# A change to a kernel

A Trainium2 kernel in raw Bass for eight cores. Each change is traced through the code before it is run; then its result is given, and at the end why.

## The inputs

From the reference program:

~~~python
kernel_name = 'mk_seq_preln_d2_jaxref_1024_bb2b7e'
~~~

The reference program's inputs, by name, type and shape, before any split over the cores:

~~~text
L0_attn_x: float32 [8, 2048, 1024]
L0_attn_Wz: float32 [1024, 1024]
L0_attn_bz: float32 [1024]
L0_attn_Wh: float32 [1024, 1024]
L0_attn_bh: float32 [1024]
L0_attn_gamma: float32 [1024]
L0_attn_beta: float32 [1024]
L0_ffn_W_fc: float32 [4096, 1024]
L0_ffn_b_fc: float32 [4096]
L0_ffn_A_fc: float32 [16, 1024]
L0_ffn_B_fc: float32 [4096, 16]
L0_ffn_W_proj: float32 [1024, 4096]
L0_ffn_b_proj: float32 [1024]
L0_ffn_A_proj: float32 [16, 4096]
L0_ffn_B_proj: float32 [1024, 16]
L1_attn_time_decay: float32 [1024]
L1_attn_time_first: float32 [1024]
L1_attn_time_mix_k: float32 [1, 1, 1024]
L1_attn_time_mix_v: float32 [1, 1, 1024]
L1_attn_time_mix_r: float32 [1, 1, 1024]
L1_attn_Wk: float32 [1024, 1024]
L1_attn_Wv: float32 [1024, 1024]
L1_attn_Wr: float32 [1024, 1024]
L1_attn_Wo: float32 [1024, 1024]
L1_ffn_weight: float32 [1024, 1024]
L1_ffn_aux_weight1: float32 [1024, 1024]
L1_ffn_aux_weight2: float32 [1024, 1024]
L1_ffn_bias: float32 [1024]
~~~

## The kernel

This version passes the check below. Parts that the changes do not touch are left out, as marked.

~~~python
import numpy as np
import concourse.bass as bass
import concourse.mybir as mybir
from concourse.bass_utils import run_bass_kernel_spmd
F32 = mybir.dt.float32
BF16 = mybir.dt.bfloat16
AF = mybir.ActivationFunctionType
OP = mybir.AluOpType
AX = mybir.AxisListType
P = 128
D = 1024
KT = 8
N = 512
NT = 4
T = N * NT
LN_EPS = 1e-5
MAGIC = 12582912.0
R_LOW = 40.0
KB = 1024
STEPS = 14
LNEXP = "natural_log_exp_and_others"
SIGM = "sigmoid_and_others"
GELU = "gelu_and_others"
NO = (0,) * STEPS
HALF = (slice(0, 4), slice(4, 8))
LN1_AT = {0: {1: range(0, 4), 2: range(4, 8)}, 1: {3: range(0, 4), 4: range(4, 8)}, 2: {5: range(0, 4), 6: range(4, 8)}}
ROW1_AT = {0: 3, 1: 5, 2: 7}
NORM1_AT = {0: {4: (0,), 5: (1,), 6: (2,), 7: (3,)}, 1: {6: (0,), 7: (1,), 8: (2,), 9: (3,)}, 2: {8: (0, 1), 9: (2,), 10: (3,)}}
HS_LATE = {6: range(0, 4), 7: range(4, 7)}
# ... lines 30 to 36 stand in the diff
FFCAP = {1: (0,) * 12 + (2, 2), 2: (1,) * 8 + (3,) * 6, 3: (1, 2) * 4 + (3,) * 6}
POST_Q, POST_F = 2, 3
FC_IN_L = (("fc", 24), ("fc", 25))
WO_AHEAD, WO_IN_F = 6, (0, 1, 2, 6, 7)
def group(i):
    hf, r = divmod(i, 24)
    if r < 16:
        return "fc", hf, 16 * hf + r, 8 * hf + r // 4
    return "pr", hf, r - 16, 8 * hf + 4 + (r - 16) // 2
def plan():
    quant, ff, n, i, step = {}, {}, 0, 0, 0
    while n < 64 or i < 48:
        t, s = divmod(step, STEPS) if step < NT * STEPS else (NT, step - NT * STEPS)
        q = QUANT.get(t, NO)[s] if t < NT else POST_Q
        f = FFCAP.get(t, NO)[s] if t < NT else POST_F
        before = i
        quant[t, s], ff[t, s] = [], []
        while q and n < 64 and (n < 12 or before > max(k for k in range(48) if group(k)[3] == n // 4 - 3)):
            quant[t, s].append(n)
            n, q = n + 1, q - 1
        have = n if t == NT else n - len(quant[t, s])
        while f and i < 48 and 4 * group(i)[3] + 3 < have and (i % 24 < 16 or before >= i - i % 24 + 16):
            ff[t, s].append(i)
            i, f = i + 1, f - 1
        step += 1
    return quant, ff, max(s for t, s in ff if t == NT) + 1
def max_of(c):
    w, r = divmod(c, 32)
    return (r // 16) * 8 + 4 * w + (r % 16) // 4, r % 4
def quant_buf(n):
    return n % 2 if n < Q_EARLY else (n - Q_EARLY) % 4
# ... lines 68 to 81 left out
    def at(self, *key):
        return self.sem, (self.known[key] if self.known is not None else self.by)
# ... lines 84 to 89 left out
    def wait_ge(self, sem, val):
        if self.met.get(sem.name, 0) < val:
            self.e.wait_ge(sem, val)
            self.met[sem.name] = val
class Ring:
    def __init__(self, banks):
        self.free = [(b, None) for b in banks]
        self.bank = {}
    def take(self, *key):
        b, before = self.free.pop(0)
        self.bank[key] = b
        return b, before
    def give(self, *key):
        self.free.append((self.bank[key], key))
def program(nc, known):
# ... lines 105 to 126 left out
    def at(name, off, shape, dt):
        return nc.alloc_sbuf_tensor_at(name, shape, dt, offset=base + off)
# ... lines 129 to 185 left out
    tw, vw, sw, gw, yw = Gate(te), Gate(ve), Gate(se), Gate(ge), Gate(sy)
# ... lines 187 to 206 left out
    RED, MXALL, QSC = ev("reduced"), ev("max_all"), ev("scale")
    G_, U_, SC = ev("gate_g"), ev("gate_u"), ev("scan_h")
# ... lines 209 to 211 left out
    XSUB, XH = ev("x1_sub"), ev("x1_hat")
# ... lines 213 to 236 left out
    L, F = Ring((0, 1, 2, 3)), Ring((6, 7))
    emptied = {"z": GC, "h": G_, "comp": CE, "lora": QW, "scale": QSC, "fc": HMD, "pr": X2,
               "k": EKD, "v": KVM, "r": ERL, "wo": X3, "last": YO, "mean": ROWA, "sq": VAR}
    quant_at, ff_at, post = plan()
# ... lines 241 to 252 left out
    def ring_of(kind, *key):
        if kind in ("comp", "lora") or kind in ("fc", "pr") and key[0] > 0 and (kind, key[1]) not in FC_IN_L:
            return F
        if kind in ("k", "v", "r") and key == (NT - 1, 0) or kind == "wo" and key[0] == NT - 1 and key[1] in WO_IN_F:
            return F
        return L
# ... lines 259 to 261 left out
    def pe():
        sq = [0, 3]
        turn = [None]
        lora_ring = [F]
        next_tile = []
        def bank(ring, kind, *key):
            b, before = ring.take(kind, *key)
            if before is not None:
                tw.wait_ge(*emptied[before[0]].at(*before[1:]))
            return ps(b)
        def stat(kind, t, kk, vector_sq=False):
            i = sq[0] % sq[1]
            sq[0] += 1
            if kk == 0:
                tw.wait_ge(*CONST.at())
                if kind in ("l3", "l4"):
                    bank(L, "mean", kind, t)
                    bank(L, "sq", kind, t)
                elif (kind, t) != PAIR_ORDER[0]:
                    bk, bt = PAIR_ORDER[PAIR_ORDER.index((kind, t)) - 1]
                    if bk == "h":
                        tw.wait_ge(*HMUL.at(bt, KT - 1))
                    elif bk == "x":
                        tw.wait_ge(*XH.at(bt, 1))
                    elif bt == 0:
                        tw.wait_ge(*XH.at("ln1", 1))
                    else:
                        tw.wait_ge(*ROWA.at("l", bt))
                        tw.wait_ge(*VAR.at("l", bt))
            bs, bq = stat_banks(kind, t)
            tw.wait_ge(*SQ.at(kind, t, kk))
            if vector_sq:
                tw.wait_ge(*SQV.at(kind, t, kk))
            te.matmul(bs, ONES[:], SQC[i][:], start=(kk == 0), stop=(kk == KT - 1))
            te.matmul(bq, ONES[:], SQQ[i][:], start=(kk == 0), stop=(kk == KT - 1)).then_inc(PST.mark(kind, t, kk), 1)
            if kind in ("l3", "l4") and kk == KT - 1:
                L.give("mean", kind, t)
                L.give("sq", kind, t)
        def gate(t, m):
            ms = slice(m % 4 * P, (m % 4 + 1) * P)
            tw.wait_ge(*WZD[m // 4].at())
            b = bank(L, "z", t, m)
            for kk in range(KT):
                if t == 0:
                    tw.wait_ge(*XH.at("ln1", kk // 4))
                else:
                    tw.wait_ge(*XN1.at(t, kk // 2))
                ins = te.matmul(b, WZb[:, m // 4, kk, ms], XB[t % 2][:, kk, :], start=(kk == 0), stop=(kk == KT - 1))
            ins.then_inc(PZ.mark(t, m), 1)
            tw.wait_ge(*WHD[m // 4].at())
            b = bank(L, "h", t, m)
            for kk in range(KT):
                ins = te.matmul(b, WHb[:, m // 4, kk, ms], XB[t % 2][:, kk, :], start=(kk == 0), stop=(kk == KT - 1))
            ins.then_inc(PH.mark(t, m), 1)
            L.give("z", t, m)
            if t == 0 or m > 0:
                L.give("h", t, m)
        def comp(i):
            r, h = (i % 16) // 2, i % 2
            hs = slice(h * N, (h + 1) * N)
            if i < 16:
                tw.wait_ge(*A1D.at())
                tw.wait_ge(*A2D.at())
                lw, rw, c = A1b, A2b, r
            else:
                tw.wait_ge(*W1D[r // 4].at())
                tw.wait_ge(*CE.at(14 + h))
                lw, rw, c = W1b[r // 4], PPb, r % 4
            b = bank(F, "comp", i)
# ... lines 331 to 333 left out
            F.give("comp", i)
        def scale(w):
            tw.wait_ge(*MXC.at(w))
            b = bank(L, "scale", w)
            te.matmul(b[:, 0:1], ONE1[:], MX[0:1, 33:34], start=True, stop=True).then_inc(PSC.mark(w), 1)
            L.give("scale", w)
        def lora(n):
            j, u = divmod(n, 4)
            hf, i = divmod(j, 8)
            if i < 4:
                c = 4 * hf + i
                tw.wait_ge(*LSC.at("fc"))
# ... lines 346 to 352 left out
            else:
                tw.wait_ge(*LSC.at("pr"))
# ... lines 355 to 365 left out
        def ffn_w(g):
            tw.wait_ge(*(QW.at(4 * g + 3, 1) if g < 16 else FPD[g % 3].at(g)))
            return FP[g % 3]
        def fc(t, f):
# ... lines 370 to 372 left out
            tw.wait_ge(*(XH.at(0, 1) if t == 0 else XFD.at(t)))
# ... lines 374 to 381 left out
            if f == 31 and t + 1 < NT:
                stream[turn[0]].append(("xf", t + 1))
        def pr(t, hf, m):
# ... lines 385 to 387 left out
            ring = L if t == 0 else F
            b = bank(ring, "pr", t, hf, m)
            for kk in range(16):
                tw.wait_ge(*HMD.at(t, 16 * hf + kk))
# ... lines 392 to 396 left out
        def give_back(g):
            if 16 <= g + 3 < 16 * NT:
                stream[turn[0]].append(("fp", g + 3))
        def l1_w(n):
            tw.wait_ge(*(LWC if n < 10 else LWD)[n % 3].at(n))
            return LW[n % 3]
        def l1_give(n):
            if 10 <= n + 3 < 12 * NT:
                (stream[turn[0]] if (n + 3) % 12 >= 3 or turn[0] == NT else next_tile).append(("l1", n + 3))
        def kvr(v, m):
            n = 12 * v + m
            w = l1_w(n)[:, 0:3 * D].rearrange("p (k c) -> p k c", k=KT)
            tw.wait_ge(*MIX.at(v, KT - 1, 2))
            for j, (done, kind) in enumerate(((PK, "k"), (PV, "v"), (PR_, "r"))):
                b = bank(L, kind, v, m)
# ... lines 412 to 414 left out
            for kind in "krv":
                L.give(kind, v, m)
            l1_give(n)
        def kvr_begin(v, kks):
            w = l1_w(12 * v)[:, 0:3 * D].rearrange("p (k c) -> p k c", k=KT)
            for kk in kks:
                tw.wait_ge(*MIX.at(v, kk, 2))
                for j, (done, kind) in enumerate(((PK, "k"), (PV, "v"), (PR_, "r"))):
                    b = bank(F, kind, v, 0) if kk == 0 else ps(F.bank[kind, v, 0])
                    ins = te.matmul(b, w[:, kk, j * P:(j + 1) * P], XM[j][:, kk, :], start=(kk == 0), stop=(kk == KT - 1))
                    if kk == KT - 1:
                        ins.then_inc(done.mark(v, 0), 1)
            if kk == KT - 1:
                for kind in "krv":
                    F.give(kind, v, 0)
                l1_give(12 * v)
        def wo(v, m):
# ... lines 432 to 435 left out
            for kk in range(KT):
                tw.wait_ge(*RW.at(v, kk))
# ... lines 438 to 442 left out
        def wo_begin(v):
            for kk in range(KT):
                tw.wait_ge(*RW.at(v, kk))
# ... lines 446 to 455 left out
        def last(v, m):
            n = 12 * v + 10 + m // 4
            w = l1_w(n)[:].rearrange("p (k c) -> p k c", k=KT)
            b = bank(L, "last", v, m)
            for kk in range(KT):
                tw.wait_ge(*X4.at(v, kk // 4))
                ins = te.matmul(b, w[:, kk, (m % 4) * P:(m % 4) * P + P], RWb[:, kk, :], start=(kk == 0), stop=(kk == KT - 1))
            ins.then_inc(PLA.mark(v, m), 1)
            L.give("last", v, m)
            if m % 4 == 3:
                l1_give(n)
        for kk in range(KT):
            stat("l", 0, kk, kk % 2 == 0)
        gate(0, 0)
        ncomp, nfill, nl3, ended = 0, 0, 0, []
        for t in range(NT + 1):
            for s in range(STEPS if t < NT else post):
                turn[0] = (t, s)
                stream[t, s] = []
                quants = list(quant_at[t, s])
                if (t, s) == (2, 0):
                    lora_ring[0] = L
                    L.free += F.free
                    F.free = []
                if t in (2, 3) and s == 11:
                    quants = quants[soon:]
                if quants:
                    lora(quants.pop(0))
                if t < NT and s == 8:
                    stat("h", t, 7)
                if 0 < t < NT and s == 0:
                    L.give("h", t, 0)
                if t < NT and s < 7:
                    gate(t, s + 1)
                if t + 1 < NT and s == 11:
                    gate(t + 1, 0)
                if quants and t < NT and s in (0, 1, 2, 3, 4, 5, 6, 7, 8, 11):
# ... lines 493 to 506 stand in the diff
                    else:
                        pr(0, hf, num)
                        while t == NT and nl3 <= num - 2:
                            stat("l3", 0, nl3)
                            nl3 += 1
                if quants and t < NT:
                    lora(quants.pop(0))
                if t in (2, 3) and s == 10:
                    soon = 3 - len(quant_at[t, 10])
                    for n in quants + quant_at[t, 11][:soon]:
                        lora(n)
                    quants = []
                if t < NT and s == 10:
                    for kk in range(KT):
                        stat("x", t, kk)
                for kk in LN1_AT.get(t, {}).get(s, ()):
                    stat("l", t + 1, kk)
                if t < NT:
                    for kk in HS_AT[t].get(s, ()):
                        stat("h", t, kk)
                for n in quants:
                    lora(n)
                for _ in range(COMP.get(t, NO)[s] if t < NT else 0):
                    comp(ncomp)
                    ncomp += 1
                for _ in range(FILL.get(t, NO)[s] if t < NT else 0):
# ... lines 533 to 538 stand in the diff
            stream[t] = []
            def fcs(a, b):
                for f in range(a, b):
                    fc(t, f)
            def prs(hf, a, b):
                for m in range(a, b):
                    pr(t, hf, m)
                    if hf == 1 and m >= 2:
                        stat("l3", t, m - 2)
            fcs(0, 2)
            stat("l3", v, 6)
            stat("l3", v, 7)
            fcs(2, 16)
            prs(0, 0, 5)
            for m in range(0, KT, 2):
                kvr(v, m)
                kvr(v, m + 1)
                if m > 0:
                    prs(0, 4 + m // 2, 5 + m // 2)
            if t < NT - 1:
                fcs(16, 22)
                for m in range(KT):
                    wo(v, m)
                    if m >= 2:
                        stat("l4", v, m - 2)
                fcs(22, 23)
                stat("l4", v, 6)
                stat("l4", v, 7)
                fcs(23, 32)
                for m in range(KT):
                    last(v, m)
            else:
                fcs(16, 32)
            prs(1, 0, 8)
            stream[t] += next_tile
            next_tile.clear()
        v = NT - 1
        turn[0] = NT
        stream[NT] = []
        for m in range(KT):
            wo(v - 1, m)
            if m == 1:
                stat("l3", v, 6)
                stat("l3", v, 7)
            if m >= 2:
# ... lines 584 to 593 stand in the diff
        for kk in range(4):
            stat("l4", v, kk, kk % 2 == 1)
        for m in range(WO_AHEAD, KT):
            wo(v, m)
        for kk in range(4, KT):
            stat("l4", v, kk, kk % 2 == 1)
        for m in range(KT):
            last(v, m)
    def bank_of(kind, *key):
        return ps((F if (kind,) + key in F.bank else L).bank[(kind,) + key])
    def stat_banks(kind, t):
        if kind in ("l3", "l4"):
            return bank_of("mean", kind, t), bank_of("sq", kind, t)
        return ps(4), ps(5)
    def dve():
        ve.memset(ONES[:], 1.0 / D).then_inc(CONST.mark("ones"), 1)
        ve.memset(ONE1[:], 1.0).then_inc(CONST.mark("one1"), 1)
        ve.memset(CAR[:], 0.0).then_inc(CONST.mark("car"), 1)
        ve.memset(MX[:], 0.0).then_inc(CONST.mark(), 1)
        vw.wait_ge(*SMD.at())
        ve.tensor_scalar(DR[:, 0:8], SM[:, 0:8], -1.0, None, OP.mult).then_inc(DR1.mark("neg"), 1)
        ve.tensor_scalar(DR[:, 8:16], SM[:, 8:16], 0.5, None, OP.add).then_inc(DR1.mark(), 1)
        def var_rows(kind, t):
            bs, bq = stat_banks(kind, t)
            vw.wait_ge(*PST.at(kind, t, KT - 1))
            vw.wait_ge(*ROWA.at(kind, t))
            if kind in ("h", "x") or (kind, t) == ("l", 0):
                ve.tensor_sub(bq, bq, SQT[:]).then_inc(VAR.mark(kind, t), 1)
            else:
                rs = RS[1 if kind == "l4" else 0]
                ve.tensor_sub(rs[:], bq, rs[:]).then_inc(VAR.mark(kind, t), 1)
        def gate(t, m):
# ... lines 626 to 635 left out
            if t > 0:
                vw.wait_ge(*CARH.at(t - 1))
                vw.wait_ge(*XH.at(t - 1, 1))
            init = 0.0 if t == 0 else CAR[:, m:m + 1]
            ve.tensor_tensor_scan(H[:, m, :], CG[i][:], SG[i][:], init, OP.mult, OP.subtract).then_inc(SC.mark(t, m), 1)
# ... lines 641 to 672 left out
        def x1_sub(t):
            bs, _ = stat_banks("x", t)
            vw.wait_ge(*PST.at("x", t, KT - 1))
            vw.wait_ge(*X1.at(t, KT - 1))
            for i, hs in enumerate(HALF):
                ve.tensor_sub(H[:, hs, :], X[t][:, hs, :], bc(bs, 4)).then_inc(XSUB.mark(t, i), 1)
        def x1_scale(t):
            _, bq = stat_banks("x", t)
            vw.wait_ge(*XSUB.at(t, 1))
            vw.wait_ge(*ROW.at("x", t))
            vw.wait_ge(*PH.at(t, KT - 1))
            out = XF if t == 0 else XB[t % 2]
            for i, hs in enumerate(HALF):
                ve.tensor_mul(out[:, hs, :], H[:, hs, :], bc(bq, 4)).then_inc(XH.mark(t, i), 1)
        def reduce(c):
# ... lines 688 to 692 left out
            ve.tensor_reduce(MX[:, col:col + 1], MB[c % 4][:], AX.X, OP.max, apply_absolute_value=True).then_inc(RED.mark(c), 1)
            if col == 31:
                vw.wait_ge(*RED.at(c))
# ... lines 696 to 737 left out
        def mix(v, ks):
            mu, rs = MU[0], RS[0]
            vw.wait_ge(*ROW.at("l3", v))
            if v == 0:
                vw.wait_ge(*PH.at(3, KT - 1))
                vw.wait_ge(*XH.at(3, 1))
                vw.wait_ge(*XNO[0].at(2))
            else:
                vw.wait_ge(*PR_.at(v - 1, KT - 1))
            for kk in ks:
                i = kk % 2
                xn, dx = XN[i], DX[i]
                if (v, kk) >= (0, 2):
                    vw.wait_ge(*MIX.at(*((v, kk - 2) if kk >= 2 else (v - 1, kk + 6)), 2))
                vw.wait_ge(*X2.at(v, 1, kk))
                ve.tensor_sub(xn[:, 1:N + 1], X[v][:, kk, :], mu[:]).then_inc(MIXC.mark(v, kk, "sub"), 1)
                ve.tensor_copy(xn[:, 0:1], CAR[:, 8 + kk:9 + kk]).then_inc(MIXC.mark(v, kk, "first"), 1)
                vw.wait_ge(*MIXC.at(v, kk, "sub"))
                ve.tensor_mul(xn[:, 1:N + 1], xn[:, 1:N + 1], rs[:]).then_inc(MIXC.mark(v, kk, "mul"), 1)
                vw.wait_ge(*MIXC.at(v, kk, "mul"))
                ve.tensor_sub(dx[:], xn[:, 1:N + 1], xn[:, 0:N]).then_inc(MIXC.mark(v, kk, "dx"), 1)
                if v < NT - 1:
                    ve.tensor_copy(CAR[:, 8 + kk:9 + kk], xn[:, N:N + 1]).then_inc(MIXC.mark(v, kk, "keep"), 1)
                vw.wait_ge(*MIXC.at(v, kk, "dx"))
                for j in range(3):
                    ve.scalar_tensor_tensor(XM[j][:, kk, :], dx[:], SM[:, 64 + 8 * j + kk:65 + 8 * j + kk],
                                            xn[:, 0:N], OP.mult, OP.add).then_inc(MIX.mark(v, kk, j), 1)
# ... lines 765 to 792 left out
                fa = CAR[:, 40 + m:41 + m]
                ve.tensor_mul(ALF[:, 0:1], ca, fa).then_inc(ALFI.mark(v, m, "a"), 1)
                ve.tensor_mul(BET[:, 0:1], cb, fa).then_inc(ALFI.mark(v, m), 1)
            else:
                ve.memset(ALF[:, 0:1], 0.0).then_inc(ALFI.mark(v, m, "a"), 1)
                ve.memset(BET[:, 0:1], 0.0).then_inc(ALFI.mark(v, m), 1)
            ew = DR[:, 24 + m:25 + m].to_broadcast([P, N])
            eu = DR[:, 16 + m:17 + m]
            vw.wait_ge(*KVM.at(v, m))
            vw.wait_ge(*ALFI.at(v, m))
            vw.wait_ge(*DR2.at())
            ve.tensor_tensor_scan(ALF[:, 1:N + 1], ew, num[:], ALF[:, 0:1], OP.mult, OP.add).then_inc(SCA.mark(v, m), 1)
            ve.tensor_tensor_scan(BET[:, 1:N + 1], ew, EK[i][:], BET[:, 0:1], OP.mult, OP.add).then_inc(SCB.mark(v, m), 1)
            vw.wait_ge(*SCA.at(v, m))
            ve.scalar_tensor_tensor(num[:], num[:], eu, ALF[:, 0:N], OP.mult, OP.add).then_inc(N1.mark(v, m), 1)
            if v < NT - 1:
                ve.tensor_copy(ca, ALF[:, N:N + 1]).then_inc(CARC.mark(v, m, "a"), 1)
            vw.wait_ge(*SCB.at(v, m))
            ve.scalar_tensor_tensor(den[:], EK[i][:], eu, BET[:, 0:N], OP.mult, OP.add).then_inc(D1.mark(v, m), 1)
            if v < NT - 1:
                ve.tensor_copy(cb, BET[:, N:N + 1]).then_inc(CARC.mark(v, m), 1)
            vw.wait_ge(*D1.at(v, m))
            vw.wait_ge(*ERD.at(v, m))
            if v < NT - 1:
                vw.wait_ge(*CARC.at(v, m))
            ve.scalar_tensor_tensor(den[:], ER[i][:], 1.0, den[:], OP.add, OP.mult).then_inc(D2.mark(v, m), 1)
        def rwkv(v, m):
            vw.wait_ge(*DRC.at(v, m))
            vw.wait_ge(*N1.at(v, m))
            if v > 0:
                vw.wait_ge(*PLA.at(v - 1, KT - 1))
# ... lines 824 to 836 stand in the diff
                if v == NT - 1 and m % 2 == 0 and m > 0:
                    square(m - 1)
            if v == NT - 1:
                square(KT - 1)
        def ln4_norm(v):
            mu, rs = MU[1], RS[1]
            vw.wait_ge(*PWO.at(v, KT - 1))
            vw.wait_ge(*RW.at(v, KT - 1))
            vw.wait_ge(*X3.at(v, KT - 1))
            vw.wait_ge(*ROWA.at("l4", v, "mu"))
            for hf, hs in enumerate(HALF):
                ve.tensor_sub(HX[hf][:], X[v][:, hs, :], bc(mu[:], 4)).then_inc(L4S.mark(v, hf), 1)
            vw.wait_ge(*ROW.at("l4", v))
            for hf, hs in enumerate(HALF):
                vw.wait_ge(*L4S.at(v, hf))
                ve.tensor_mul(RWb[:, hs, :], HX[hf][:], bc(rs[:], 4)).then_inc(X4.mark(v, hf), 1)
        def last(v):
            vw.wait_ge(*L4S.at(v, 1))
            for m in range(KT):
                vw.wait_ge(*TNH.at(v, m))
                ve.tensor_add(X[v][:, m, :], X[v][:, m, :], bank_of("last", v, m)).then_inc(YO.mark(v, m), 1)
        for kk in range(0, KT, 2):
            if kk >= 3:
                vw.wait_ge(*PST.at("l", 0, kk - 3))
            vw.wait_ge(*xin_ready(0, kk))
            ve.tensor_mul(SQQ[kk % 3][:], X[0][:, kk, :], X[0][:, kk, :]).then_inc(SQV.mark("l", 0, kk), 1)
        var_rows("l", 0)
        bs, bq = stat_banks("l", 0)
        for i, hs in enumerate(HALF):
            ve.tensor_sub(H[:, hs, :], X[0][:, hs, :], bc(bs, 4)).then_inc(XSUB.mark("ln1", i), 1)
        vw.wait_ge(*XSUB.at("ln1", 1))
        vw.wait_ge(*ROW.at("l", 0))
        for i, hs in enumerate(HALF):
            ve.tensor_mul(XB[0][:, hs, :], H[:, hs, :], bc(bq, 4)).then_inc(XH.mark("ln1", i), 1)
        for i, hs in enumerate(HALF):
            vw.wait_ge(*XH.at("ln1", i))
            ve.tensor_add(X[0][:, hs, :], X[0][:, hs, :], XB[0][:, hs, :]).then_inc(YS.mark(0, 2 * i + 1), 1)
        nfill, ended, scaled, late = 0, [], [], []
        for t in range(NT + 1):
            for s in range(STEPS if t < NT else post):
                quants = list(quant_at[t, s])
                fills = range(nfill, nfill + (FILL.get(t, NO)[s] if t < NT else 0))
                nfill += len(fills)
                if t < NT and s < 8:
                    gate(t, s)
                if t < NT and s == 7:
                    vw.wait_ge(*SC.at(t, 7))
                    ve.tensor_copy(CAR[:, 0:8], H[:, :, N - 1]).then_inc(CARH.mark(t), 1)
                if ROW1_AT.get(t) == s:
                    var_rows("l", t + 1)
                if t < NT and s == 9:
# ... lines 888 to 894 stand in the diff
                for hf, num in late:
                    pr_add(0, hf, num)
                late = []
                if scaled:
                    scale_end(scaled.pop())
                scaled, ended = ended, []
                for c in fills:
                    reduce(c)
                    if c % 32 == 31:
                        ended.append("fc" if c == 31 else "pr")
                for n in quants:
                    quant(n)
                if t < NT and s == 8:
                    var_rows("h", t)
# ... lines 909 to 915 stand in the diff
                        late.append((hf, num))
                    elif kind == "pr":
# ... lines 918 to 923 stand in the diff
                wkv(v, m)
                if m > 0:
                    rwkv(v, m - 1)
                if t < NT and m % 2 == 0:
                    pr_add(t, 0, 4 + m // 2)
            rwkv(v, KT - 1)
        for t in range(1, NT):
            v = t - 1
            def pr_adds(hf, a, b):
                for m in range(a, b):
                    pr_add(t, hf, m)
            var_rows("l3", v)
            mix(v, range(0, 6))
            pr_adds(0, 0, 1)
            mix(v, range(6, 7))
            pr_adds(0, 1, 2)
            mix(v, range(7, 8))
            pr_adds(0, 2, 4)
            wkvs(v, t)
            if t < NT - 1:
                wo_add(v)
                var_rows("l4", v)
                ln4_norm(v)
                last(v)
# ... lines 948 to 961 stand in the diff
        ln4_norm(v)
        last(v)
    def act():
        table = [None]
        def act_set(name):
            if table[0] != name:
                se.preload_act_table_set(name)
                table[0] = name
        slots = [None, None, None]
        sq = [0, 3]
        sqt = [None]
        def stat(kind, t, kk, src, vector_sq=False):
            i = sq[0] % sq[1]
            sq[0] += 1
            if slots[i] is not None:
                sw.wait_ge(*PST.at(*slots[i]))
            slots[i] = (kind, t, kk)
            if vector_sq:
                se.activation(SQC[i][:], src, AF.Copy).then_inc(SQ.mark(kind, t, kk), 1)
            else:
                se.activation(SQC[i][:], src, AF.Copy).then_inc(SQ.mark(kind, t, kk, "copy"), 1)
                se.activation(SQQ[i][:], src, AF.Square).then_inc(SQ.mark(kind, t, kk), 1)
        def row_a(kind, t):
            bs, bq = stat_banks(kind, t)
            sw.wait_ge(*PST.at(kind, t, KT - 1))
            if kind in ("h", "x") or (kind, t) == ("l", 0):
                if sqt[0] is not None:
                    sw.wait_ge(*VAR.at(*sqt[0]))
                sqt[0] = (kind, t)
                se.activation(SQT[:], bs, AF.Square).then_inc(ROWA.mark(kind, t), 1)
            else:
# ... lines 993 to 1016 left out
        def gate(t, m):
# ... lines 1018 to 1021 left out
            if (t, m) >= (0, 2):
                sw.wait_ge(*SC.at(*((t, m - 2) if m >= 2 else (t - 1, m + 6))))
# ... lines 1024 to 1039 left out
        def add_b(t):
            sw.wait_ge(*XSUB.at(t, 1))
            for k in range(KT):
                se.activation(X[t][:, k, :], X[t][:, k, :], AF.Identity, bias=SM[:, 32 + k:33 + k]).then_inc(XB_.mark(t, k), 1)
# ... lines 1044 to 1071 left out
        for t in range(NT + 1):
            for s in range(STEPS if t < NT else post):
                if t == NT and s == 0:
                    sq[:] = [0, 2]
                for n in quant_at[t, s]:
                    if n in (0, 16):
                        lora_scale("fc" if n == 0 else "pr")
                if t < NT and s < 7:
                    gate(t, s + 1)
                if t < NT and s == 8:
                    sw.wait_ge(*SC.at(t, 7))
                    stat("h", t, 7, H[:, 7, :])
                    row_a("h", t)
                    row_b("h", t)
                if t < NT and s == 10:
                    for kk in range(KT):
                        sw.wait_ge(*X1.at(t, kk))
                        stat("x", t, kk, X[t][:, kk, :])
                    row_a("x", t)
                if t < NT and s == 11:
                    row_b("x", t)
                if t + 1 < NT and s == 12:
                    gate(t + 1, 0)
                for kk in LN1_AT.get(t, {}).get(s, ()):
                    sw.wait_ge(*xin_ready(t + 1, kk))
                    stat("l", t + 1, kk, X[t + 1][:, kk, :])
                if ROW1_AT.get(t) == s + 1:
                    row_a("l", t + 1)
                if ROW1_AT.get(t) == s:
                    row_b("l", t + 1)
                if t < NT:
# ... lines 1103 to 1109 stand in the diff
                    ncomp += 1
                for i in ff_at[t, s]:
                    kind, hf, num, _ = group(i)
                    if kind == "fc":
                        gelu(0, num)
# ... lines 1115 to 1120 stand in the diff
            act_set(LNEXP)
            sw.wait_ge(*KMX.at(v, m))
            if (v, m) >= (0, 2):
                sw.wait_ge(*D1.at(*((v, m - 2) if m >= 2 else (v - 1, m + 6))))
            elif v == 0:
                sw.wait_ge(*SC.at(3, KT - 1))
            se.activation(EK[i][:], bank_of("k", v, m), AF.Exp, bias=nmx).then_inc(EKD.mark(v, m), 1)
            if v > 0:
                se.activation(CAR[:, 40 + m:41 + m], nmo, AF.Exp, scale=-1.0, bias=nmx).then_inc(CF.mark(v, m), 1)
            sw.wait_ge(*PR_.at(v, m))
            if (v, m) >= (0, 2):
                sw.wait_ge(*D2.at(*((v, m - 2) if m >= 2 else (v - 1, m + 6))))
            se.activation(ER[i][:], bank_of("r", v, m), AF.Relu, bias=SM[:, 122:123]).then_inc(ERL.mark(v, m), 1)
            sw.wait_ge(*ERL.at(v, m))
            se.activation(ER[i][:], ER[i][:], AF.Exp, scale=-1.0, bias=SM[:, 122:123]).then_inc(ERD.mark(v, m), 1)
        def recip(v, m):
            den = DEN[m % 4]
            sw.wait_ge(*D2.at(v, m))
            se.activation(den[:], den[:], AF.Ln).then_inc(DLN.mark(v, m), 1)
            sw.wait_ge(*DLN.at(v, m))
            se.activation(den[:], den[:], AF.Exp, scale=-1.0).then_inc(DRC.mark(v, m), 1)
        def l4_rows(v):
            for kk in range(KT):
                sw.wait_ge(*X3.at(v, kk))
                stat("l4", v, kk, X[v][:, kk, :], v == NT - 1 and kk % 2 == 1)
            row_a("l4", v)
            row_b("l4", v)
        def kvrs(v):
            for m in range(KT):
                kvr(v, m)
                if m >= 1:
# ... lines 1152 to 1157 left out
        def tanhs(v):
            act_set(GELU)
            for m in range(KT):
                b = bank_of("last", v, m)
# ... lines 1162 to 1178 left out
                gelus(22, 32)
                tanhs(v)
            else:
                gelus(19, 32)
            for kk in range(6):
                stat_x2(t, kk)
        v = NT - 1
        stat_x2(v, 6)
        stat_x2(v, 7)
        row_a("l3", v)
        row_b("l3", v)
        l4_rows(v - 1)
        tanhs(v - 1)
        kvrs(v)
        l4_rows(v)
        tanhs(v)
    def pool():
        def cast(e, out, in_):
            ge.dma_start(out=out, in_=in_, max_dma_last_dim=8192).then_inc(e.mark(), 16)
        def max_one(w):
            gw.wait_ge(*MXALL.at(w))
            if w == "pr":
                gw.wait_ge(*PSC.at("fc"))
            ge.tensor_reduce(MX[0:1, 33:34], MX[:, 32:33], AX.C, OP.max).then_inc(MXC.mark(w), 1)
        gw.wait_ge(*XIN[0, 1].at())
        for h in range(2):
            cast(WZD[h], WZb[:, h], WZ[h])
            cast(WHD[h], WHb[:, h], WH[h])
            if h == 0:
                gw.wait_ge(*WZD[0].at())
        nfill, ncomp = 0, 0
# ... lines 1210 to 1216 stand in the diff
                for _ in range(COMP.get(t, NO)[s]):
                    ncomp += 1
                    if ncomp == 16:
                        gw.wait_ge(*PC.at(15))
                        cast(W1D[1], W1b[1][:], W1T[1])
                    if ncomp == 24:
                        gw.wait_ge(*PC.at(23))
                        cast(LORD, LOR[:], LORI)
                for _ in range(FILL.get(t, NO)[s]):
                    nfill += 1
                    if nfill in (32, 64):
                        max_one("fc" if nfill == 32 else "pr")
        def l1_cast(n):
            if n >= 3:
                gw.wait_ge(*l1_w_used(n - 3))
                gw.wait_ge(*L1S[n - 3].at())
            else:
                gw.wait_ge(*PH.at(3, KT - 1))
            out, src = (LW[n % 3][:, 0:3 * D], KVR[n]) if n < 8 else (LW[n % 3][:], WO[n - 8])
            ge.dma_start(out=out, in_=src, max_dma_last_dim=8192).then_inc(LWC[n % 3].mark(n), 16)
        def l1_store(n):
            gw.wait_ge(*LWC[n % 3].at(n))
            out, src = (KVRD[n], LW[n % 3][:, 0:3 * D]) if n < 8 else (WOD[n - 8], LW[n % 3][:])
# ... lines 1240 to 1247 stand in the diff
                gw.wait_ge(*YO.at(v, 4 * h + 3))
                ge.dma_start(out=YT[:, v, 4 * h:4 * h + 4, :], in_=X[v][:, 4 * h:4 * h + 4, :]).then_inc(YOUT[v, h].mark(), 16)
    def sp():
        def x_half(t, h):
            sy.dma_start(out=X[t][:, 4 * h:4 * h + 4, :], in_=XT[:, t, 4 * h:4 * h + 4, :]).then_inc(XIN[t, h].mark(), 16)
        def max_load(c):
            j, u = max_of(c)
            if c >= 4:
                yw.wait_ge(*RED.at(c - 4))
            sy.dma_start(out=MB[c % 4][:], in_=WQ[j, :, u * D:(u + 1) * D]).then_inc(MBD[c % 4].mark(c), 16)
        def quant_load(n):
            j, u = divmod(n, 4)
            b = quant_buf(n)
            before = [p for p in range(n) if quant_buf(p) == b]
            if before:
                yw.wait_ge(*QW.at(before[-1], 1))
            elif b < 2:
                yw.wait_ge(*PC.at(15))
            else:
                yw.wait_ge(*XN1.at(3, 3))
            sy.dma_start(out=QB[b][:], in_=WQ[j, :, u * D:(u + 1) * D]).then_inc(QBD[b].mark(n), 16)
        def quant_store(j):
            yw.wait_ge(*QW.at(4 * j + 3, 1))
            sy.dma_start(out=QD[j], in_=FP[j % 3][:]).then_inc(QDO[j % 3].mark(j), 16)
        def x2n_store(t):
            yw.wait_ge(*XH.at(t, 1))
            sy.dma_start(out=XND[t], in_=XB[t % 2][:]).then_inc(XNO[t % 2].mark(t), 16)
        def x2n_load(t):
            yw.wait_ge(*PFC.at(t - 1, 31))
            yw.wait_ge(*XNO[t % 2].at(t))
# ... lines 1278 to 1291 left out
                yw.wait_ge(*L1S[n - 3].at())
            sy.dma_start(out=out[:, 0:3 * D if i < 8 else 4 * D], in_=src).then_inc(LWD[n % 3].mark(n), 16)
        def stream_loads(step):
            for kind, n in stream[step]:
                if kind == "fp":
                    ffn_load(n)
                elif kind == "l1":
                    l1_load(n)
                else:
                    x2n_load(n)
        sy.dma_start(out=SM[:], in_=SMI).then_inc(SMD.mark(), 16)
        x_half(0, 0)
        x_half(0, 1)
        yw.wait_ge(*WHD[0].at())
        x_half(1, 0)
        x_half(1, 1)
        for c in range(4):
            max_load(c)
        nload, ncomp, nquant = 4, 0, 0
        for t in range(NT + 1):
            for s in range(STEPS if t < NT else post):
                for _ in range(FILL.get(t, NO)[s] if t < NT else 0):
                    if nload < 64:
                        max_load(nload)
                        nload += 1
                if (t, s) == (0, 12):
                    x_half(2, 0)
                    x_half(2, 1)
                for _ in range(COMP.get(t, NO)[s] if t < NT else 0):
                    ncomp += 1
                    if ncomp == 32:
# ... lines 1323 to 1329 stand in the diff
                        quant_store(n // 4)
                    ahead = 2 if n + 2 < Q_EARLY + 2 else 4
                    while nquant < 64 and nquant <= n + ahead:
                        quant_load(nquant)
                        nquant += 1
                if (t, s) == (1, 5):
                    quant_load(0)
                    quant_load(1)
                    nquant = 2
                if (t, s) == (2, 2):
                    yw.wait_ge(*RED.at(63))
# ... lines 1341 to 1346 stand in the diff
            for h in range(2):
                yw.wait_ge(*YOUT[t, h].at())
        for e in (PLA, YO, TNH, RW):
            yw.wait_ge(*e.end())
    pe()
    dve()
    act()
    pool()
    sp()
    return {name: e.count for name, e in evs.items()}
def new_bass():
    return bass.Bass("TRN2", target_bir_lowering=False, dynamic_dma_scratch_size=4096)
def build():
    known = program(new_bass(), None)
    nc = new_bass()
    assert program(nc, known) == known
    return nc
def _prep_shared(inputs):
    f = np.float32
    c = np.ascontiguousarray
    def lhs(w):
        return c(np.asarray(w, f).reshape(KT, P, -1).transpose(1, 0, 2))
    def halves(w):
        return c(np.asarray(w, f).reshape(KT, P, 2, N).transpose(2, 1, 0, 3))
    def col(v, n):
        return np.asarray(v, f).reshape(n, P).T
    sm = np.zeros((P, 128), f)
    sm[:, 0:8] = col(inputs["L0_attn_bz"], 8)
    sm[:, 8:16] = col(inputs["L0_attn_bh"], 8)
    sm[:, 16:24] = col(inputs["L0_attn_gamma"], 8)
    sm[:, 24:32] = col(inputs["L0_attn_beta"], 8)
# ... lines 1378 to 1418 left out
def kernel(**inputs):
# ... lines 1420 to 1423 left out
    for b in range(8):
        xt = x[b].T.reshape(KT, P, NT, N).transpose(1, 2, 0, 3)
        in_maps.append(dict(XT=np.ascontiguousarray(xt), **shared))
    res = run_bass_kernel_spmd(nc, in_maps, core_ids=list(range(8)))
    out = []
    for r in res.results:
        y = np.asarray(r["YT"], np.float32)
        out.append(y.transpose(2, 0, 1, 3).reshape(D, T).T)
    return np.stack(out, axis=0)
~~~

## The check

Each version is built for the chip and then run in the instruction-level simulator with its race detector on. The run must end, and the outputs must be finite and agree with the reference within bounds. A version can fail by a data race, a semaphore race, a deadlock, NaN or inf, wrong values, a read of memory that it has not written, or a refusal by the build. The simulator fills memory that was never written with NaN and refuses most reads of bytes that still belong to an earlier tile.

## Change 1, to the kernel above

~~~diff
--- before.py
+++ after.py
@@ -30,7 +30,7 @@
 HS_SOON = {3: range(0, 2), 4: range(2, 4), 5: range(4, 5), 6: range(5, 6), 7: range(6, 7)}
 HS_AT = {0: HS_SOON, 1: HS_LATE, 2: {7: range(0, 7)}, 3: HS_SOON}
 COMP = {0: (0, 0, 0, 0, 0, 0, 0, 2, 3, 3, 3, 3, 2, 2), 1: (2, 2, 2, 2, 2, 2, 2, 0, 0, 0, 0, 0, 0, 0)}
-FILL = {0: (0, 1, 1, 2, 2, 2, 2, 2, 3, 2, 2, 2, 2, 1), 1: (3, 3, 3, 2, 2, 2, 3, 2, 3, 2, 2, 3, 2, 2),
+FILL = {0: (0, 0, 1, 2, 2, 2, 2, 2, 3, 2, 2, 2, 2, 2), 1: (2, 2, 2, 3, 3, 3, 3, 2, 3, 2, 2, 3, 2, 2),
         2: (2, 2, 2, 0, 0, 0, 0, 0, 0, 0, 0, 0, 0, 0)}
 QUANT = {1: (0, 0, 0, 0, 0, 0, 0, 0, 1, 1, 1, 1, 2, 2), 2: (1, 1, 1, 2, 2, 2, 2, 2, 2, 2, 2, 2, 2, 2),
          3: (2, 2, 2, 2, 2, 2, 2, 2, 3, 2, 3, 2, 3, 2)}
@@ -493,14 +493,11 @@
                     lora(quants.pop(0))
                 if t == NT and s == 0:
                     sq[:] = [0, 2]
-                    tw.wait_ge(*XH.at(3, 1))
-                    L.free.append((4, None))
-                    F.free += [L.free.pop(0), L.free.pop(0), (5, None)]
                 if ended:
                     scale(ended.pop())
                 for e, i in enumerate(ff_at[t, s]):
                     kind, hf, num, _ = group(i)
-                    if quants and t < NT and e == (1 if s == 13 else 2):
+                    if quants and t < NT and e == 2:
                         lora(quants.pop(0))
                     if kind == "fc":
                         fc(0, num)
@@ -533,6 +530,9 @@
                     nfill += 1
                     if nfill in (32, 64):
                         ended.append("fc" if nfill == 32 else "pr")
+        tw.wait_ge(*XH.at(3, 1))
+        L.free.append((4, None))
+        F.free += [L.free.pop(0), L.free.pop(0), (5, None)]
         for t in range(1, NT):
             v = t - 1
             turn[0] = t
@@ -584,10 +584,10 @@
                 stat("l4", v - 1, m - 2)
         stat("l4", v - 1, 6)
         stat("l4", v - 1, 7)
-        kvr_begin(v, range(0, 4))
+        kvr_begin(v, range(0, 5))
         for m in range(KT):
             last(v - 1, m)
-        kvr_begin(v, range(4, 8))
+        kvr_begin(v, range(5, 8))
         for m in range(1, KT):
             kvr(v, m)
         wo_begin(v)
@@ -824,13 +824,13 @@
             else:
                 vw.wait_ge(*XNO[1].at(3))
             ve.tensor_mul(RWb[:, m, :], NUM[m % 4][:], DEN[m % 4][:]).then_inc(RW.mark(v, m), 1)
-        def wo_add(v):
+        def wo_add(v, ms=range(KT)):
             def square(m):
                 vw.wait_ge(*X3.at(v, m))
                 if m > 1:
                     vw.wait_ge(*PST.at("l4", v, m - 2))
                 ve.tensor_mul(SQQ[m % 2][:], X[v][:, m, :], X[v][:, m, :]).then_inc(SQV.mark("l4", v, m), 1)
-            for m in range(KT):
+            for m in ms:
                 vw.wait_ge(*PWO.at(v, m))
                 vw.wait_ge(*X2.at(v, 1, m))
                 ve.tensor_add(X[v][:, m, :], X[v][:, m, :], bank_of("wo", v, m)).then_inc(X3.mark(v, m), 1)
@@ -888,7 +888,7 @@
                     h_scale(t)
                 if t < NT and s == 10:
                     h_add(t)
-                if t < NT and s == 12:
+                if t < NT - 1 and s == 12:
                     x1_scale(t)
                 for j in NORM1_AT.get(t, {}).get(s, ()):
                     norm1(t + 1, j)
@@ -909,7 +909,11 @@
                     h_sub(t)
                 if t < NT and s == 11:
                     var_rows("x", t)
-                    x1_sub(t)
+                    if t < NT - 1:
+                        x1_sub(t)
+                if (t, s) == (NT, post - 1):
+                    x1_sub(NT - 1)
+                    x1_scale(NT - 1)
                 for i in ff_at[t, s]:
                     kind, hf, num, _ = group(i)
                     if kind == "pr" and t < NT:
@@ -918,6 +922,8 @@
                         pr_add(0, hf, num)
         def wkvs(v, t):
             k_max(v, 0)
+            if v == NT - 1:
+                last(v - 1)
             for m in range(KT):
                 if m + 1 < KT:
                     k_max(v, m + 1)
@@ -948,14 +954,13 @@
             pr_adds(1, 0, 8)
         v = NT - 1
         var_rows("l3", v)
-        wo_add(v - 1)
-        mix(v, range(0, 3))
+        for i in range(4):
+            wo_add(v - 1, range(2 * i, 2 * i + 2))
+            mix(v, range(i, i + 1))
         var_rows("l4", v - 1)
-        mix(v, range(3, 4))
+        mix(v, range(4, 5))
         ln4_norm(v - 1)
-        mix(v, range(4, 7))
-        last(v - 1)
-        mix(v, range(7, 8))
+        mix(v, range(5, 8))
         wkvs(v, NT)
         wo_add(v)
         var_rows("l4", v)
@@ -1103,7 +1108,7 @@
                     for kk in HS_AT[t].get(s, ()):
                         sw.wait_ge(*SC.at(t, kk))
                         stat("h", t, kk, H[:, kk, :])
-                if t < NT and s == 13:
+                if t < NT - 1 and s == 13:
                     add_b(t)
                 for _ in range(COMP.get(t, NO)[s] if t < NT else 0):
                     comp(ncomp)
@@ -1115,6 +1120,7 @@
                     while kind == "pr" and t == NT and nl3 <= num - 2:
                         stat_x2(0, nl3)
                         nl3 += 1
+        add_b(NT - 1)
         def kvr(v, m):
             i = m % 2
             nmx, nmo = CAR[:, 16 + m:17 + m], CAR[:, 24 + m:25 + m]
@@ -1210,7 +1216,7 @@
         for t in range(NT):
             for s in range(STEPS):
                 if (t, s) == (0, 2):
-                    gw.wait_ge(*RED.at(nfill - 1))
+                    gw.wait_ge(*SC.at(0, 0))
                     cast(A1D, A1b[:], A1T)
                     cast(A2D, A2b[:], A2I)
                     cast(W1D[0], W1b[0][:], W1T[0])
@@ -1240,8 +1246,9 @@
             ge.dma_start(out=out, in_=src).then_inc(L1S[n].mark(), 16)
         for n in range(10):
             l1_cast(n)
-            if n >= 1:
-                l1_store(n - 1)
+            if n >= 2:
+                l1_store(n - 2)
+        l1_store(8)
         l1_store(9)
         for v in range(NT):
             for h in range(2):
@@ -1323,7 +1330,7 @@
                         yw.wait_ge(*CE.at(31))
                         for h in range(2):
                             sy.dma_start(out=WCD[h], in_=WCe[:, :, h * N:(h + 1) * N]).then_inc(WCO.mark(h), 16)
-                if t < NT and t > 0 and s == 12:
+                if 0 < t < NT - 1 and s == 12:
                     x2n_store(t)
                 for n in quant_at[t, s]:
                     if n % 4 == 3:
@@ -1341,6 +1348,7 @@
                     x_half(3, 0)
                     x_half(3, 1)
                 stream_loads((t, s))
+        x2n_store(NT - 1)
         for t in range(1, NT + 1):
             stream_loads(t)
         for t in range(NT):
~~~

### Trace

1. The diff, hunk by hunk:
   - `FILL`: per-step counts of reduce/max_load for t=0 and t=1.
   - PE: the `XH.at(3, 1)` wait and the transfer of banks 4 and 5 to rings L and F move from (NT,0) to after the step loop. The mid-ff lora position becomes `e == 2`.
   - PE tail: `kvr_begin` splits 0..4 / 5..7 instead of 0..3 / 4..7, with `last(v - 1, m)` still between.
   - DVE: `wo_add` gains `ms`. `x1_sub(3)` and `x1_scale(3)` move to (NT, post-1). `wkvs` calls `last(v - 1)` after `k_max(v, 0)` for v=3. The tail interleaves `wo_add(2)` pairs with mix.
   - ACT: `add_b(3)` moves after the step loop.
   - Pool: the (0,2) wait becomes `SC.at(0, 0)`. `l1_store` lags by two.
   - SP: `x2n_store(3)` moves after the step loop.

2. `FILL`. The old t=0 row sums to 24 and the new one to 0+0+1+2·5+3+2·5 = 24. The old t=1 row sums to 34; the new one is 2+2+2+3+3+3+3+2+3+2+2+3+2+2 = 34. With the 6 of t=2 the total stays 64. Chunk 31 now falls in step (1,3) (24+2+2+2 = 30, then 33) where it was (1,2). The first quant is at (1,8), and `quant_load(0)` at (1,5). `scale("fc")` on PE comes one step after (1,3), before `lora(0)`. PE, DVE, Pool and SP use the same table, so the walks agree.

3. Pool at (0,2). `nfill` is now 0 there, and `RED.at(-1)` would have no such key; the new wait is `SC.at(0, 0)`. Does it cycle? `SC` (0,0) is the DVE scan of gate(0,0), which needs PE's gate(0,0). That needs `WZD[0]`, `WHD[0]` and `XH("ln1")`; both casts are issued before the Pool loop. Nothing there needs A1b, so no cycle.

4. Banks 4 and 5 in the post steps. At (2,0) L absorbs banks 6 and 7, giving L six banks and F none. In the post steps `pr(0,..)` and lora (through `lora_ring[0] = L`) use L, and `stat("l3", 0, ..)` holds two. Four remain, so no pop from an empty list. After the loop `L.free.append((4, None))` gives L five free and two held; then two go to F together with bank 5. Result: F has three banks, L has five including the l3 pair. DVE's late readers of banks 4 and 5 are `x1_sub(3)` and `x1_scale(3)`; the `tw.wait_ge(*XH.at(3, 1))` now stands just before the banks are offered, which orders their reuse.

5. Is DVE's late x1 able to run? `x1_scale(3)` waits on `XSUB`, `ROW.at("x", 3)` (ACT at (3,11)) and `PH.at(3, 7)`. All precede the post steps, so PE's wait is met. ACT's `add_b(3)` waits `XSUB.at(3, 1)`, so X[3] is read by x1_sub first. It also precedes `row_a("l3", 0)` on ACT's queue.

6. `x2n_store(3)` waits `XH.at(3, 1)` and is issued ahead of `stream_loads(t)` for t≥1, where the load of XND[3] waits `XNO[1].at(3)`. `mix(0,..)` waits only `XNO[0].at(2)`, which still marks inside the loop. The RWb writer keeps its `XNO[1].at(3)` wait for the first v.

7. `e == 2`. With (1,13) having two ff entries the inner lora is skipped, and `if quants and t < NT: lora(quants.pop(0))` issues it after them. n stays ascending. For t < NT, `4 * group(i)[3] + 3 < have` makes the ff of a step depend only on earlier quants, so the order is free.

8. `l1_store` lag. `l1_cast(n)` for n≥3 waits `L1S[n - 3]`. At n=3, store 0 was issued after cast 2 (n-2=0). At n=9, store 6 was issued after cast 8. Afterwards come stores 7 (after cast 9), 8 and 9. Every store is issued exactly once, before it is waited on.

9. Tail of DVE and PE, the wo part. PE's `wo(2,m)` uses L. Say three free banks a, b, c while l3 holds d, e. wo0→a, wo1→b, l3 gives d and e, wo2→c; l4 mean→a waits `X3(2,0)`, sq→b waits `X3(2,1)`. DVE supplies both in `wo_add(2, range(0,2))`. wo5→c waits X3(2,2), wo6→d X3(2,3), wo7→e X3(2,4). The interleaved mixes wait `PR_.at(2, 7)`, ROW l3 and DVE's own X2, all available by then. No cycle. In `wo_add` the `square` calls need v==3, so the partial ranges do not repeat them.

10. Now `kvr_begin(3, range(0, 5))`: it needs `MIX(3,0..4)`, which DVE issues before `ln4_norm(2)`. It takes all three F banks for k, v, r of (3,0). PE then issues `last(2, 0..7)`, each by `bank(L, "last", v, m)`, and only afterwards `kvr_begin(v, range(5, 8))`.

11. How far does `last(2, m)` get? L has five banks in all. `last(2,0)` to `last(2,4)` take the five; each is given back at once in the ring. `last(2,5)` pops the bank of `last(2,0)`, and `emptied` maps "last" to `YO`, so PE executes a wait for `YO.at(2, 0)`. That value exceeds anything PE has waited for on YO, so the Gate does not drop it.

12. Who marks `YO(2,0)`? DVE's `last(2)`: `ve.tensor_add(...).then_inc(YO.mark(v, m), 1)`. It formerly stood between `mix(v, range(4, 7))` and `mix(v, range(7, 8))`. Now it is inside `wkvs(3, NT)`, after `k_max(v, 0)`. DVE's order is mix 5..7, `k_max(3,0)`, `last(2)`.

13. What does `k_max(3,0)` need? Its body is left out, but it yields `KMX`, the maximum from which ACT exponentiates the k bank, so its input is the finished k product of (3,0). That product is complete only at `if kk == KT - 1: ins.then_inc(done.mark(v, 0), 1)`, kk=7, in the second `kvr_begin`. On PE that call is queued behind `last(2,5)`.

14. The cycle: PE at `last(2,5)` waits YO(2,0); YO(2,0) is behind DVE's `k_max(3,0)`; that waits PK(3,0); PK(3,0) is behind PE's `last(2,5)`. ACT cannot break it: `tanhs(2)` only marks TNH, and YO comes from DVE alone. Compute queues hold program order, PE's only reordering being early weight loads per the Trainium skill's TensorE page. Had `k_max` no wait that implies the k product complete, it would read unfinished PSUM, a race; a kernel that passes must have one.

15. Weighing: steps 2 to 9 close on printed lines. Step 14 holds on every schedule, since eight `last` tiles must go through five L banks before PK(3,0) is produced. The forecast is a hang in the tail, with the unseen body of `k_max` the only reservation.

Verdict before the run: it deadlocks (chance of passing: 4 in 100).

### Result

The version deadlocked.

~~~text
DeadlockException: Deadlock detected!
simulate(): machine quiescent with 5 timeline(s) still parked — deadlock:
  Core 0: PE waits for DVE, DVE waits for PE.
  Core 0: PE is stuck at I-5242 (EventSemaphore, just before kernel.py:462): y_sum (Sem197) is 16 and must be >= 17. DVE I-8211 (TensorTensor, kernel.py:857) would add 1, but comes 6 instructions after I-8205, where DVE is stuck; 15 more instructions would add to it.
  Core 0: DVE is stuck at I-8205 (EventSemaphore, just before kernel.py:772): k_mm (Sem225) is 24 and must be >= 25. PE I-5278 (Matmult, kernel.py:424) would add 1, but comes 36 instructions after I-5242, where PE is stuck; 7 more instructions would add to it.
  Core 0: SP is stuck at I-10728 (EventSemaphore, just before kernel.py:1300): last_mm (Sem229) is 21 and must be >= 24. PE I-5250 (Matmult, kernel.py:462) would add 1, but comes 8 instructions after I-5242, where PE is stuck; 10 more instructions would add to it.
  Core 0: PL is stuck at I-10259 (EventSemaphore, just before kernel.py:1256): y_sum (Sem197) is 16 and must be >= 20. DVE I-8211 (TensorTensor, kernel.py:857) would add 1, but comes 6 instructions after I-8205, where DVE is stuck; 15 more instructions would add to it.
  Core 0: ACT is stuck at I-10033 (EventSemaphore, just before kernel.py:1169): last_mm (Sem229) is 21 and must be >= 22. PE I-5250 (Matmult, kernel.py:462) would add 1, but comes 8 instructions after I-5242, where PE is stuck; 10 more instructions would add to it.
~~~

## Trying a fix

Step 14 found this cycle. PE's I-5242 is `last(2,5)` wanting y_sum 17, or YO(2,0); DVE's I-8205 is the wait of `k_max(3,0)` for k_mm 25, or PK(3,0). SP's and ACT's last_mm 21 is 16 plus step 11's five tiles; Pool waits behind them for y_sum 20.

~~~diff
--- before.py
+++ after.py
@@ -922,7 +922,7 @@
                         pr_add(0, hf, num)
         def wkvs(v, t):
-            k_max(v, 0)
             if v == NT - 1:
                 last(v - 1)
+            k_max(v, 0)
             for m in range(KT):
                 if m + 1 < KT:
~~~

DVE now adds each `last(2,m)` bank once ACT marks TNH, with nothing from PE's second `kvr_begin` needed first. PE's later tiles get their banks, then PK(3,0) follows. `mix(3, 5..7)` needs no result of those tiles, so it may stay in front. No count or buffer changes. What remains is a race or deadlock in the new tail that the stop hid; the rings, weight slots and waits there are otherwise as before. Chance of passing: 88 in 100.

The patched version passed the check.

The run confirms that the cycle is gone and that the tail behind it passes; the patched version was not run on a chip. The swap cures the fault. It gives up only having `k_max(3, 0)` ahead of `last(2)`; all of `last(2)` still follows `mix(3, 7)`. The call could also stand in the tail, before `wkvs(v, NT)` or before a separate `mix(v, range(7, 8))`. "Pool waits behind them" is false if it means SP and ACT: Pool waits for DVE's adds.

## Why change 1 failed

The rule is the code's: two in-order queues hang when each waits for a later instruction of the other. Before the change, `last(v - 1)` stood ahead of `mix(v, range(7, 8))`, and so of `k_max`, and its adds freed the banks without the finished k product. A chip would hang too: the waits are in the program, and the Trainium skill's page on debugging hangs names unsatisfiable semaphore waits as a cause.

The trace in hindsight. Steps 10 to 14 decided it, and the message bears them out. Step 13 rested on the left-out body of `k_max`; the DVE wait on `k_mm` settles it. Step 6 is false in "`mix(0,..)` waits only `XNO[0].at(2)`": that branch also waits `PH.at(3, KT - 1)` and `XH.at(3, 1)`, besides `ROW` and `X2`. Its conclusion on XNO stands. Step 5 is false in "All precede the post steps": `XSUB` for t = 3 is now marked by `x1_sub(NT - 1)` at (NT, post - 1), just ahead of `x1_scale(NT - 1)` on DVE's own queue, so its conclusion still holds. Step 15 is too strong in "steps 2 to 9 close on printed lines": the place of `row_a("l3", 0)` on ACT's queue, which step 5 uses, is in left-out lines. Recounted and right: the `FILL` sums 24, 34 and 64, the bank walk of step 9, and the store order of step 8. The run of the patched version showed no second fault.

To carry over. When the instruction that frees a ring's bank is moved on one queue, count how many tiles the producer can issue before reusing that bank, and check that the consumer's new predecessors need nothing the producer issues after that point.
